# A change to a kernel

A Trainium2 kernel in raw Bass. Each change is traced through the code before it is run; then its result is given, and at the end why.

## The inputs

From the reference program:

~~~python
kernel_name = 'mk_gps_d1_gnn_r8_2e20fa'
~~~

The reference program's inputs, by name, type and shape:

~~~text
x: float32 [12500, 256]
src: int32 [212500]
dst: int32 [212500]
edge_weight: float32 [212500]
L0_gnn_W1: float32 [256, 256]
L0_gnn_b1: float32 [256]
L0_gnn_W2: float32 [256, 256]
L0_gnn_b2: float32 [256]
L0_gnn_eps: float32 [1]
L0_mix_w_qkv: float32 [768, 256, 5]
L0_mix_bn_gamma: float32 [768]
L0_mix_bn_beta: float32 [768]
L0_mix_w_dw: float32 [768, 1, 5]
L0_mix_w_pw: float32 [768, 32, 1]
L0_mix_w_res: float32 [256, 512, 1]
L0_mix_b_res: float32 [256]
L0_ffn_attention_mask: float32 [8, 1, 1, 512]
L0_ffn_wr: float32 [256, 1]
L0_ffn_br: float32 [1]
L0_ffn_w1: float32 [256, 1024]
L0_ffn_b1: float32 [1024]
L0_ffn_w2: float32 [1024, 256]
L0_ffn_b2: float32 [256]
~~~

## The kernel

This version passes the check below. Parts that the changes do not touch are left out, as marked.

~~~python
from contextlib import ExitStack
import numpy as np
import concourse.bass as bass
from concourse import mybir
ALU = mybir.AluOpType
ACT = mybir.ActivationFunctionType
F32 = mybir.dt.float32
I32 = mybir.dt.int32
AX_X = mybir.AxisListType.X
P = 128
D = 256
C = 2
QC = 6
HID = 1024
HC = HID // P
RING = 12
G = 7
LN_EPS = 1e-5
TINY = 1e-18
BALL = float(np.float32(1.0 - 1e-5))
AMAX = float(np.arctanh(np.float64(np.float32(1.0 - 1e-5))))
ATT_EPS = 1e-15
BIG = 1.0e6
LOWEST = -3.0e38
class Link:
    def __init__(self, eng, sem, per, i):
        self.eng, self.sem, self.per, self.n, self.i = eng, sem, per, 0, i
    def __call__(self, ins):
        self.n += 1
        ins.then_inc(self.sem, 1)
        self.eng.wait_ge(self.sem, self.i * self.per + self.n)
    def close(self):
        assert self.n == self.per, (self.n, self.per)
def build(nc, a, out):
    x, src, dst, ew = a["x"], a["src"], a["dst"], a["edge_weight"]
    N, E = x.shape[0], src.shape[0]
    NT = -(-N // P)
    NS = NT // 2
    LAST = N - (NT - 1) * P
    ET = -(-E // P)
    EC = -(-ET // P)
    FULL, TAIL = E // P, E % P
    SLOTS = -(-E // (NT * P)) + 1
    STEP_SLOTS = 2 * SLOTS
    TURNS = STEP_SLOTS // RING
    TW = EC * P + SLOTS
    TOP = N // 2 - 1
    QT = -(-TOP // P)
    QW = QT + (QT % 2)
    assert NT % (2 * G) == 0 and STEP_SLOTS % RING == 0 and TAIL
    with ExitStack() as ctx:
        def sb(name, shape, dt=F32):
            return ctx.enter_context(nc.sbuf_tensor(name, shape, dt))
        def psum(name, shape, dt=F32):
            return ctx.enter_context(nc.psum_tensor(name, shape, dt))
        def sem(name):
            return ctx.enter_context(nc.semaphore(name))
        def dram(name, shape, dt=F32):
            return nc.dram_tensor(name, shape, dt, kind="Internal").ap()
# ... lines 60 to 64 left out
        h0T = resident[:, :].rearrange("p (c n) -> p c n", c=C)
# ... lines 66 to 95 left out
        h0_sums = sb("h0_sums", [P, C, NT])
        route_w = sb("route_w", [P, NT])
        work = sb("work", [P, 10688])
        def view(base, at, *shape):
            n = 1
            for s in shape:
                n *= s
            v = base[:, at:at + n]
            if len(shape) == 2:
                v = v.rearrange("p (a b) -> p a b", b=shape[1])
            if len(shape) == 3:
                v = v.rearrange("p (a b c) -> p a b c", b=shape[1], c=shape[2])
            return v
# ... lines 109 to 153 left out
            def load(dst_ap, src_ap):
                act.dma_start(dst_ap, src_ap).then_inc(params_landed, 16)
# ... lines 156 to 190 left out
        N_CONST = 9
        def counted(eng, s, reg, by=1):
            eng.wait_ge(s, eng.snap(reg, min_val=1, max_val=1 << 20))
            eng.reg_add(reg, reg, by)
# ... lines 195 to 230 left out
        def tables_tensor(pe):
            pe.wait_ge(consts_ready, N_CONST)
            pe.wait_ge(ends_ready, 1)
            for k in range(2):
                nc.tensor.transpose(banks[k][0:EC, 0:P], ends[:, k, :], ident[:, :]).then_inc(ends_turned, 1)
            for k in range(3 * EC):
                if k < 2:
                    pe.wait_ge(ends_out, k + 1)
                if k >= 3:
                    pe.wait_ge(table_col, k - 2)
                nc.tensor.transpose(banks[k % 3][:, 0:P], rows[:, k // EC, k % EC, :], ident[:, :]
                                    ).then_inc(row_turned, 1)
        xb = [view(work, 1792 * h, G, D) for h in range(2)]
        hb = [view(work, 3584 + 1792 * h, G, D) for h in range(2)]
        st = [view(work, 7168 + 200 * h, 200) for h in range(2)]
        x_landed = [sem(f"x_landed{h}") for h in range(2)]
        xlast_clear, s0_ready = sem("xlast_clear"), sem("s0_ready")
        xn_ready, xn_stored = sem("xn_ready"), [sem(f"xn_stored{h}") for h in range(2)]
        ln_in, ln_out, h0_ready = sem("ln_in"), sem("ln_out"), sem("h0_ready")
        h0_turned, h0T_ready, gram_used = sem("h0_turned"), sem("h0T_ready"), sem("gram_used")
        gram_done = sem("gram_done")
        norm_link = sem("norm_link")
        NG = NT // G
        qkv_flat = qkv[:, :, :, :, :].rearrange("p a b c d -> p a (b c d)")
        turn_bank = [banks[0][:, 0:D], banks[1][:, 0:D], banks[2][:, 0:D], banks[3][:, 0:D],
                     qkv_flat[:, 0, 0:D], qkv_flat[:, 1, 0:D], qkv_flat[:, 2, 0:D]]
        gram = banks[4]
        NORM_LINKS = 9
        var_ready, rsqrt_seed = sem("var_ready"), sem("rsqrt_seed")
        act_norm_link = sem("act_norm_link")
        def norm_cols(h):
            pair = [view(st[h], 56 + 16 * q, 2, 8)[:, :, 0:G] for q in range(3)]
            return pair + [st[h][:, 104 + 8 * q:104 + 8 * q + G] for q in range(4)]
        def newton(v, link, y, x_, t):
            link(v.tensor_tensor(t, y, y, ALU.mult))
            link(v.scalar_tensor_tensor(t, t, -0.5, x_, ALU.mult, ALU.mult))
            link(v.scalar_tensor_tensor(y, t, 1.5, y, ALU.add, ALU.mult))
        def node_rows(t, first, n):
            if isinstance(first, int):
                r = t[first * P:(first + n) * P, :]
            else:
                r = t[bass.ds(first * P, n * P), :]
            return r.rearrange("(t p) d -> p t d", p=P)
        def norm_sync(sp):
            def load(g, h):
                sp.dma_start(xb[h], node_rows(x, g * G, G)).then_inc(x_landed[h], 16)
            def store(g, h):
                sp.wait_ge(xn_ready, g + 1)
                sp.dma_start(node_rows(xn_dram, g * G, G), xb[h]).then_inc(xn_stored[h], 16)
            load(0, 0)
            load(1, 1)
            with sp.Fori(0, NG // 2 - 2) as u:
                for h in range(2):
                    store(u * 2 + h, h)
                sp.wait_ge(h0_ready, u * (2 * G) + 2 * G)
                for h in range(2):
                    sp.wait_ge(xn_stored[h], u * 16 + 16)
                    load(u * 2 + (h + 2), h)
            for h in range(2):
                store(NG - 4 + h, h)
            sp.wait_ge(xn_stored[0], 16 * (NG // 2 - 1))
            sp.wait_ge(h0_ready, (NG - 3) * G)
            load(NG - 2, 0)
            sp.wait_ge(xn_stored[1], 16 * (NG // 2 - 1))
            sp.wait_ge(h0_ready, (NG - 2) * G)
            sp.dma_start(xb[1][:, 0:G - 1], node_rows(x, (NG - 1) * G, G - 1)).then_inc(x_landed[1], 16)
            sp.wait_ge(xlast_clear, 1)
            sp.dma_start(xb[1][0:LAST, G - 1], x[(NT - 1) * P:N, :]).then_inc(x_landed[1], 16)
            store(NG - 2, 0)
            store(NG - 1, 1)
        stats_ready = sem("stats_ready")
        def norm_vector(dve, stats_turn):
            v = nc.vector
            def step(g, h, landed):
                link = Link(dve, norm_link, NORM_LINKS, g)
                stats = view(st[h], 0, G, 6)
                mv = view(st[h], 42, G, 2)
                var, y, t, num, den, ln, s0 = norm_cols(h)
                dve.wait_ge(x_landed[h], landed)
                for k in range(G - 1):
                    v.bn_stats(stats[:, k], xb[h][:, k])
                v.bn_stats(stats[:, G - 1], xb[h][:, G - 1]).then_inc(stats_ready, 1)
                counted(dve, stats_ready, stats_turn)
                for k in range(G - 1):
                    v.bn_aggr(mv[:, k], stats[:, k])
                link(v.bn_aggr(mv[:, G - 1], stats[:, G - 1]))
                v.tensor_scalar(var[:, 0], mv[:, :, 1], LN_EPS, None, ALU.add)
                v.tensor_scalar(var[:, 1], mv[:, :, 1], TINY, None, ALU.add).then_inc(var_ready, 1)
                dve.wait_ge(rsqrt_seed, g + 1)
                newton(v, link, y, var, t)
                for k in range(G):
                    ins = v.tensor_scalar(xb[h][:, k], xb[h][:, k], mv[:, k, 0:1], y[:, 0, k:k + 1],
                                          ALU.subtract, ALU.mult)
                ins.then_inc(xn_ready, 1)
                v.tensor_tensor(t[:, 0], var[:, 1], y[:, 1], ALU.mult)
                link(v.tensor_tensor(t[:, 1], var[:, 0], y[:, 0], ALU.mult))
                v.scalar_tensor_tensor(num, t[:, 0], float(D) ** 0.5, y[:, 0], ALU.mult, ALU.mult)
                link(v.scalar_tensor_tensor(s0, t[:, 1], float(D) ** -0.5, y[:, 1], ALU.mult, ALU.mult))
                link(v.tensor_scalar(num, num, 1e-15, BALL, ALU.max, ALU.min))
                link(v.tensor_scalar(den, num, -1.0, 1.0, ALU.mult, ALU.add))
                link(v.reciprocal(den, den))
                v.scalar_tensor_tensor(num, num, 1.0, den, ALU.add, ALU.mult).then_inc(ln_in, 1)
                dve.wait_ge(ln_out, g + 1)
                v.scalar_tensor_tensor(s0, ln, 0.5, s0, ALU.mult, ALU.mult).then_inc(s0_ready, 1)
                link.close()
            with dve.Fori(0, NG // 2 - 1) as u:
                step(u * 2, 0, u * 16 + 16)
                step(u * 2 + 1, 1, u * 16 + 16)
            dve.wait_ge(xn_stored[1], 16 * (NG // 2 - 1))
            dve.wait_ge(h0_ready, (NG - 2) * G)
            v.memset(xb[1][:, G - 1], 0.0).then_inc(xlast_clear, 1)
            step(NG - 2, 0, 16 * (NG // 2))
            step(NG - 1, 1, 16 * (NG // 2 + 1))
        def norm_scalar(act):
            turned = act.alloc_register("turned")
            act.reg_mov(turned, 1)
            with act.Fori(0, NG // 2) as u:
                for h in range(2):
                    g = u * 2 + h
                    var, y, t, num, den, ln, s0 = norm_cols(h)
                    link = Link(act, act_norm_link, 1, g)
                    act.wait_ge(var_ready, g + 1)
                    link(nc.scalar.activation(t, var, ACT.Ln))
                    nc.scalar.activation(y, t, ACT.Exp, scale=-0.5).then_inc(rsqrt_seed, 1)
                    link.close()
                    act.wait_ge(ln_in, g + 1)
                    nc.scalar.activation(ln, num, ACT.Ln).then_inc(ln_out, 1)
                    act.wait_ge(s0_ready, g + 1)
                    act.wait_ge(gram_used, u * (2 * G) + h * G)
                    for k in range(G):
                        nc.scalar.activation(hb[h][:, k], xb[h][:, k], ACT.Copy, scale=s0[:, k:k + 1]
                                             ).then_inc(h0_ready, 1)
                    for k in range(G):
                        counted(act, h0_turned, turned)
                        t = g * G + k
                        for c in range(C):
                            ins = nc.scalar.activation(h0T[:, c, bass.ds(t * P, P)], turn_bank[k][:, c * P:(c + 1) * P],
                                                       ACT.Copy, accum_out=h0_sums[:, c, bass.ds(t, 1)])
                        ins.then_inc(h0T_ready, 1)
        def norm_tensor(pe):
            for b in range(4):
                nc.tensor.matmul(gram[:, b * P:(b + 1) * P], zeros[:, :], zeros[:, :], start=(b == 0), stop=False,
                                 skip_group_check=True)
            def step(g, h, first):
                for k in range(G):
                    pe.wait_ge(h0_ready, g * G + (k + 1))
                    if not first:
                        pe.wait_ge(h0T_ready, g * G + (k + 1 - G))
                    for c in range(C):
                        ins = nc.tensor.transpose(turn_bank[k][:, c * P:(c + 1) * P], hb[h][:, k, c * P:(c + 1) * P],
                                                  ident[:, :])
                    ins.then_inc(h0_turned, 1)
                    for c in range(C):
                        ins = nc.tensor.matmul(gram[:, c * D:(c + 1) * D], hb[h][:, k, c * P:(c + 1) * P], hb[h][:, k],
                                               start=False, stop=False, skip_group_check=True)
                    ins.then_inc(gram_used, 1)
            step(0, 0, True)
            step(1, 1, False)
            with pe.Fori(1, NG // 2) as u:
                step(u * 2, 0, False)
                step(u * 2 + 1, 1, False)
            nc.tensor.matmul(gram[:, 0:P], zeros[:, :], zeros[:, :], start=False, stop=True,
                             skip_group_check=True).then_inc(gram_done, 1)
# ... lines 394 to 400 left out
        def bn_scalar(act):
            link = Link(act, act_bn_link, 1, 0)
            act.wait_ge(bn_var_ready, 1)
            link(nc.scalar.activation(bn_t[:, 40:46], bn_t[:, 16:22], ACT.Ln))
            nc.scalar.activation(bn_y, bn_t[:, 40:46], ACT.Exp, scale=-0.5).then_inc(bn_seed, 1)
        act_bn_link = sem("act_bn_link")
        gw_banks = [[banks[0][:, :], banks[1][:, 0:D]], [banks[2][:, :], banks[3][:, 0:D]]]
        def bn_vector(dve):
# ... lines 409 to 411 left out
            for h in range(2):
                dve.wait_ge(xn_stored[h], 16 * (NG // 2))
            dve.wait_ge(h0T_ready, NT)
            dve.wait_ge(gram_used, NT)
            link(v.tensor_reduce(mean, h0_sums[:, :, :], AX_X, ALU.add))
            v.tensor_scalar(mean, mean, 1.0 / N, None, ALU.mult)
# ... lines 418 to 441 left out
        def bn_tensor(pe):
            pe.wait_ge(gram_read, 1)
            pe.wait_ge(params_landed, 16 * n_params)
            pe.wait_ge(h0T_ready, NT)
            for c in range(C):
                for part, (o, n) in enumerate(((0, 512), (512, 256))):
# ... lines 448 to 514 left out
        mix_link, tail_link = sem("mix_link"), sem("tail_link")
        def after(eng, s, v):
            if not (isinstance(v, int) and v <= 0):
                eng.wait_ge(s, v)
        def row_range(t, first, n):
            return t[bass.ds(first, n), :] if not isinstance(first, int) else t[first:first + n, :]
        def remainder(eng, t, body):
            lo = eng.value_load(bounds[0:1, bass.ds(t * 3 + 1, 1)], min_val=0, max_val=ET + SLOTS)
            hi = eng.value_load(bounds[0:1, bass.ds(t * 3 + 2, 1)], min_val=0, max_val=ET)
            with eng.If(lo < hi):
                with eng.Fori(lo, hi) as m:
                    body(m)
        def main_sync(sp):
            def load_xn(i, h):
                after(sp, sup_ready, i * 2 + (h - 1))
                sp.dma_start(xnin[h], row_range(xn_dram, i * (2 * P) + h * P, P)).then_inc(xnin_landed[h], 16)
            def load_x(j, h, n=P):
                after(sp, out_ready, j * 2)
                sp.dma_start(xin[h][:n], row_range(x, j * (2 * P) + h * P, n)).then_inc(xin_landed[h], 16)
            def store(j, h, n=P):
                sp.wait_ge(out_ready, j * 2 + (h + 1))
                sp.dma_start(row_range(pair_dram, j * (2 * P) + h * P, P), pair[h].rearrange("p a d -> p (a d)")
                             ).then_inc(pair_stored[h], 16)
                sp.dma_start(row_range(out, j * (2 * P) + h * P, n), pair[h][:n, 0]).then_inc(base_stored[h], 16)
            sp.wait_ge(bn_ready, 1)
            load_xn(0, 0)
            load_xn(0, 1)
            with sp.Fori(1, NS) as i:
                load_xn(i, 0)
                load_x(i - 1, 0)
                load_xn(i, 1)
                load_x(i - 1, 1)
                store(i - 1, 0)
                store(i - 1, 1)
            load_x(NS - 1, 0)
            load_x(NS - 1, 1, LAST)
            store(NS - 1, 0)
            store(NS - 1, 1, LAST)
        def main_pool(pool):
            pool.wait_ge(table_col, 3 * EC)
            pool.wait_ge(bounds_landed, 16)
            for h in range(2):
                pool.wait_ge(xn_stored[h], 16 * (NG // 2))
            turn, rem = pool.alloc_register("turn_p"), pool.alloc_register("rem_p")
            stage = pool.alloc_register("stage_p")
            pool.reg_mov(stage, 1)
            pool.reg_mov(turn, 1)
            pool.reg_mov(rem, 1)
            def rem_body(m):
                counted(pool, rem_ready, rem)
                nc.gpsimd.indirect_dma_start(out=rem_msg[:, :], out_offset=None, in_=xn_dram[:, :],
                                             in_offset=bass.IndirectOffsetOnAxis(ap=rem_src[:, :], axis=0)
                                             ).then_inc(rem_landed, 16)
            with pool.Fori(0, NS) as i:
                for h in range(2):
                    counted(pool, staged, stage)
                    for k in range(SLOTS):
                        q = (h * SLOTS + k) % RING
                        counted(pool, slot_used, turn)
                        nc.gpsimd.indirect_dma_start(
                            out=msg[q][:, :], out_offset=None, in_=xn_dram[:, :],
                            in_offset=bass.IndirectOffsetOnAxis(ap=src_stage[h][:, k:k + 1], axis=0)
                        ).then_inc(msg_landed[q], 16)
                    remainder(pool, i * 2 + h, rem_body)
        def main_scalar(act):
            s = nc.scalar
            def mix_norms(i, h):
                act.wait_ge(s2_done, i * 2 + (h + 1))
                after(act, om_ready, i * 2 + h)
                s.activation(sq_ts[0], qkv[:, :, :, 0, :].rearrange("p r i c -> p (r i) c"),
                             ACT.Square, accum_out=nsq[h][:, 0:1])
                s.activation(sq_ts[1], qkv[:, :, :, 1, :].rearrange("p r i c -> p (r i) c"),
                             ACT.Square, accum_out=nsq[h][:, 1:2])
                s.activation(rk, qkv[:, 1].rearrange("p i s c -> p (i s c)"), ACT.Relu).then_inc(nsq_ready, 1)
            def mix_s_seed(i, h, link):
                act.wait_ge(tot_ready, i * 2 + (h + 1))
                link(s.activation(s_t[h], nsq[h], ACT.Ln))
                s.activation(s_y[h], s_t[h], ACT.Exp, scale=-0.5).then_inc(s_seed, 1)
            def mix_v(i, h):
                act.wait_ge(s_ready, i * 2 + (h + 1))
                s.activation(vs, qkv[:, 2].rearrange("p i s c -> p (i s c)"), ACT.Identity, scale=s_col[h],
                             bias=att_eps_col).then_inc(vs_ready, 1)
            def mix_n3(i, h, link):
                act.wait_ge(om_ready, i * 2 + (h + 1))
                link(s.activation(sq_om, om, ACT.Square, accum_out=n3sq[h]))
                link(s.activation(n3_t[h], n3sq[h], ACT.Ln, bias=tiny_col))
                s.activation(n3_y[h], n3_t[h], ACT.Exp, scale=-0.5).then_inc(n3_ready, 1)
            def mix_outT(i, h):
                act.wait_ge(om_turned, i * 2 + (h + 1))
                after(act, ft_done, i * 2 + h)
                s.activation(outT.rearrange("p c n -> p (c n)"), banks[2 if h == 0 else 1][:, :], ACT.Copy
                             ).then_inc(outT_ready, 1)
            def mix_n4(i, h):
                act.wait_ge(ft_read, i * 2 + (h + 1))
                return s.activation(sq_ft[h], ft[h], ACT.Square, accum_out=n4sq[:, h:h + 1])
            def mix_n4_seed(i, link):
                link(mix_n4(i, 1))
                link(s.activation(n4_t, n4sq, ACT.Ln, bias=tiny_col))
                s.activation(n4_y, n4_t, ACT.Exp, scale=-0.5).then_inc(n4_ready, 1)
            def mix_exp(i):
                act.wait_ge(n4c_ready, i + 1)
                s.activation(e4, n4, ACT.Exp, scale=-2.0).then_inc(th_ready, 1)
            def tail_var_seed(j, link):
                act.wait_ge(var2_ready, j + 1)
                link(s.activation(tail_t, tail_var, ACT.Ln))
                s.activation(tail_y, tail_t, ACT.Exp, scale=-0.5).then_inc(var2_seed, 1)
            def tail_supT(j, h):
                act.wait_ge(sup_turned, j * 2 + (h + 1))
                after(act, w1_done, j)
                s.activation(supT[:, :, h * P:(h + 1) * P], banks[h][:, 0:D].rearrange("p (c n) -> p c n", c=C),
                             ACT.Copy).then_inc(supT_ready, 1)
            def tail_g1(j):
                act.wait_ge(w1_done, j + 1)
                after(act, w2_done, j * 2)
                for c in range(C):
                    ins = s.activation(gT[:, c], banks[2][:, c * D:(c + 1) * D], ACT.Relu, bias=b1_col[:, c:c + 1])
                ins.then_inc(g1_ready, 1)
            def step(i, j):
                mix = Link(act, act_mix_link, 8, i)
                tail = Link(act, act_tail_link, 1, j)
                after(act, s2_done, i * 2)
                for q in range(3):
                    act.wait_ge(h1_done, i * 3 + (q + 1))
                    for e in range(2):
                        k = 2 * q + e
                        ins = s.activation(h2T[:, k], banks[q][:, e * D:(e + 1) * D], ACT.Relu,
                                           scale=bn_a[:, k:k + 1], bias=bn_b[:, k:k + 1])
                    ins.then_inc(h2_ready, 1)
                if j is not None:
                    tail_supT(j, 0)
                    tail_supT(j, 1)
                mix_norms(i, 0)
                if j is not None:
                    tail_g1(j)
                mix_s_seed(i, 0, mix)
                mix_v(i, 0)
                mix_n3(i, 0, mix)
                if j is not None:
                    tail_var_seed(j, tail)
                mix_norms(i, 1)
                mix_outT(i, 0)
                mix_s_seed(i, 1, mix)
                mix_v(i, 1)
                mix_n3(i, 1, mix)
                mix_n4(i, 0)
                mix_outT(i, 1)
                mix_n4_seed(i, mix)
                mix_exp(i)
                mix.close()
            act.wait_ge(bn_ready, 1)
            step(0, None)
            with act.Fori(1, NS) as i:
                step(i, i - 1)
            tail_supT(NS - 1, 0)
            tail_supT(NS - 1, 1)
            tail_g1(NS - 1)
            tail_var_seed(NS - 1, Link(act, act_tail_link, 1, NS - 1))
        MIX_LINKS, TAIL_LINKS = 31, 13
        def main_vector(dve, stats_turn):
            v = nc.vector
            rem = dve.alloc_register("rem_v")
            dve.reg_mov(rem, 1)
            def one_hot(dst_ap, h, m):
                return v.tensor_scalar(dst_ap, iota_t[h][:, :], dstT[:, bass.ds(m, 1)], ewT[:, bass.ds(m, 1)],
                                       ALU.is_equal, ALU.mult)
            def start_tile(i, h):
                t = i * 2 + h
                lo = dve.value_load(bounds[0:1, bass.ds(t * 3, 1)], min_val=0, max_val=ET)
                after(dve, slot_used, i * STEP_SLOTS + h * SLOTS)
                v.tensor_scalar(iota_t[h][:, :], iota[:, :], tile_col[:, bass.ds(t, 1)], None, ALU.add
                                ).then_inc(iota_ready, 1)
                v.tensor_scalar(src_stage[h][:, :], srcT[:, bass.ds(lo, SLOTS)], 0.0, None, ALU.add
                                ).then_inc(staged, 1)
                return lo
            def edge(i, k, lo):
                dve.wait_ge(slot_used, i * STEP_SLOTS + (k + 1))
                if k % SLOTS == 0:
                    dve.wait_ge(iota_ready, i * 2 + (k // SLOTS + 1))
                one_hot(sel[k % RING][:, :], k // SLOTS, lo + k % SLOTS).then_inc(sel_ready, 1)
            def rem_edges(i, h):
                def body(m):
                    dve.wait_ge(rem_used, dve.snap(rem, min_val=1, max_val=1 << 20))
                    v.tensor_scalar(rem_src[:, :], srcT[:, bass.ds(m, 1)], 0.0, None, ALU.add)
                    one_hot(rem_sel[:, :], h, m).then_inc(rem_ready, 1)
                    dve.reg_add(rem, rem, 1)
                remainder(dve, i * 2 + h, body)
            def mix_norms(i, h, link):
                dve.wait_ge(nsq_ready, i * 2 + (h + 1))
                v.tensor_reduce(sumk[h], rk.rearrange("p (g d) -> p g d", d=32), AX_X, ALU.add)
                link(v.scalar_tensor_tensor(nsq[h][:, 1:2], nsq[h][:, 0:1], TINY, nsq[h][:, 1:2], ALU.add, ALU.add))
                v.tensor_scalar(nsq[h][:, 0:1], nsq[h][:, 0:1], TINY, None, ALU.add).then_inc(tot_ready, 1)
            def mix_scale(i, h, link):
                dve.wait_ge(s_seed, i * 2 + (h + 1))
                newton(v, link, s_y[h], nsq[h], s_t[h])
                link(v.tensor_scalar(s_y[h], s_y[h], AMAX, 1.0, ALU.mult, ALU.min))
                v.tensor_tensor(s_col[h], s_y[h][:, 0:1], s_y[h][:, 1:2], ALU.min).then_inc(s_ready, 1)
# ... lines 711 to 723 left out
            def mix_c(i, h, link):
                dve.wait_ge(n3_ready, i * 2 + (h + 1))
                newton(v, link, n3_y[h], n3sq[h], n3_t[h])
                link(v.tensor_tensor(n3_t[h], s_col[h], s_col[h], ALU.mult))
                link(v.scalar_tensor_tensor(c_col[h], n3_y[h], AMAX, n3_t[h], ALU.mult, ALU.min))
            def mix_ft(i, h):
                dve.wait_ge(ft_done, i * 2 + (h + 1))
                v.scalar_tensor_tensor(ft[h], banks[0 if h == 0 else 2][:, 0:D], c_col[h], bres_row[:, :],
                                       ALU.mult, ALU.add).then_inc(ft_read, 1)
            def mix_n4(i, link):
                dve.wait_ge(n4_ready, i + 1)
                newton(v, link, n4_y, n4sq, n4_t)
                v.tensor_tensor(n4, n4sq, n4_y, ALU.mult).then_inc(n4c_ready, 1)
            def mix_f(i, link):
                dve.wait_ge(th_ready, i + 1)
                link(v.tensor_scalar(n4_t, e4, 1.0, None, ALU.add))
                v.tensor_scalar(e4, e4, -1.0, 1.0, ALU.mult, ALU.add)
                link(v.reciprocal(n4_t, n4_t))
                link(v.tensor_tensor(e4, e4, n4_t, ALU.mult))
                link(v.scalar_tensor_tensor(f4, e4, BALL, n4_y, ALU.min, ALU.mult))
            def take_sup(i, h):
                dve.wait_ge(agg_done, i * 2 + (h + 1))
                dve.wait_ge(xnin_landed[h], i * 16 + 16)
                after(dve, sup_turned, i * 2 + (h - 1))
                v.scalar_tensor_tensor(sup[h], xnin[h], eps1_col, agg[h][:, 0:D], ALU.mult, ALU.add
                                       ).then_inc(sup_ready, 1)
            def combine(j, h, link):
# ... lines 751 to 755 left out
                link(v.scalar_tensor_tensor(x2b[h], ft[h], f_col[h], u_row, ALU.mult, ALU.add))
                v.bn_stats(tail_stats[h], x2b[h]).then_inc(stats_ready, 1)
                if isinstance(j, int):
                    dve.wait_ge(stats_ready, NG + 2 * j + h + 1)
                else:
                    counted(dve, stats_ready, stats_turn)
                link(v.bn_aggr(tail_mv[:, h], tail_stats[h]))
            def tail_variance(j):
                v.tensor_scalar(tail_var, tail_mv[:, :, 1], LN_EPS, None, ALU.add).then_inc(var2_ready, 1)
            def tail_rstd(j, link):
                dve.wait_ge(var2_seed, j + 1)
                newton(v, link, tail_y, tail_var, tail_t)
            def tail_out(j, h, link):
                after(dve, pair_stored[h], j * 16)
                after(dve, base_stored[h], j * 16)
                link(v.tensor_scalar(pair[h][:, 1], x2b[h], tail_mv[:, h, 0:1], tail_y[:, h:h + 1], ALU.subtract, ALU.mult))
                v.tensor_tensor_reduce(u_row, pair[h][:, 1], wr_row[:, :], 1.0, 0.0, ALU.mult, ALU.add, tail_acc[:, h:h + 1])
                link(v.tensor_tensor(pair[h][:, 0], x2b[h], pair[h][:, 1], ALU.add))
                v.tensor_scalar(route_w[:, bass.ds(j * 2 + h, 1)], tail_acc[:, h:h + 1], br_col, None, ALU.add
                                ).then_inc(out_ready, 1)
            def step(i, j):
                mix = Link(dve, mix_link, MIX_LINKS, i)
                tail = Link(dve, tail_link, TAIL_LINKS, j)
                for k in range(STEP_SLOTS):
                    if k % SLOTS == 0:
                        lo = start_tile(i, k // SLOTS)
                    edge(i, k, lo)
                    if k % SLOTS == SLOTS - 1:
                        rem_edges(i, k // SLOTS)
                    if j is not None:
                        if k == 1:
                            take_sup(j, 1)
                        if k == 14:
                            combine(j, 0, tail)
                        if k == 15:
                            combine(j, 1, tail)
                            tail_variance(j)
                        if k == 17:
                            tail_rstd(j, tail)
                            tail_out(j, 0, tail)
                            tail_out(j, 1, tail)
                            tail.close()
                    for h, at in ((0, 8), (1, 16)):
                        if k == at:
                            mix_norms(i, h, mix)
                        if k == at + 2:
                            mix_scale(i, h, mix)
                        if k == at + 4:
                            mix_out(i, h, mix)
                        if k == at + 7:
                            mix_c(i, h, mix)
                    if k == 21:
                        take_sup(i, 0)
                    if k == 22:
                        mix_ft(i, 0)
                    if k == 28:
                        mix_ft(i, 1)
                    if k == 31:
                        mix_n4(i, mix)
                    if k == 33:
                        mix_f(i, mix)
                mix.close()
            step(0, None)
            with dve.Fori(1, NS) as i:
                step(i, i - 1)
            take_sup(NS - 1, 1)
            tail = Link(dve, tail_link, TAIL_LINKS, NS - 1)
            combine(NS - 1, 0, tail)
            combine(NS - 1, 1, tail)
            tail_variance(NS - 1)
            tail_rstd(NS - 1, tail)
            tail_out(NS - 1, 0, tail)
            tail_out(NS - 1, 1, tail)
            tail.close()
        def main_tensor(pe):
            te = nc.tensor
            rem = pe.alloc_register("rem_t")
            pe.reg_mov(rem, 1)
            def edge(i, k):
                h, q = k // SLOTS, k % RING
                if k % SLOTS == 0:
                    after(pe, sup_ready, i * 2 + (h - 1))
                pe.wait_ge(sel_ready, i * STEP_SLOTS + (k + 1))
                pe.wait_ge(msg_landed[q], i * (16 * TURNS) + 16 * (k // RING + 1))
                te.matmul(agg[h][:, 0:D], sel[q][:, :], msg[q][:, :], start=(k % SLOTS == 0), stop=False,
                          skip_group_check=True).then_inc(slot_used, 1)
            def end_tile(i, h):
                def body(m):
                    r = pe.snap(rem, min_val=1, max_val=1 << 20)
                    pe.wait_ge(rem_ready, r)
                    pe.wait_ge(rem_landed, r * 16)
                    te.matmul(agg[h][:, 0:D], rem_sel[:, :], rem_msg[:, :], start=False, stop=False,
                              skip_group_check=True).then_inc(rem_used, 1)
                    pe.reg_add(rem, rem, 1)
                remainder(pe, i * 2 + h, body)
                te.matmul(agg[h][:, 0:1], zeros[:, :], zeros[:, 0:1], start=False, stop=True,
                          skip_group_check=True).then_inc(agg_done, 1)
            def mix_h1(i, q):
                after(pe, ft_read if q != 1 else outT_ready, i * 2 - (1 if q == 0 else 0))
                for e in range(2):
                    k = 2 * q + e
                    for c in range(C):
                        ins = te.matmul(banks[q][:, e * D:(e + 1) * D], wqkvT[:, c, k * P:(k + 1) * P],
                                        h0T[:, c, bass.ds(i * (2 * P), 2 * P)], start=(c == 0), stop=(c == C - 1))
                ins.then_inc(h1_done, 1)
            def mix_qkv(i, h):
                pe.wait_ge(h2_ready, i * 3 + 3)
                after(pe, v_read, i * 2 + h)
                for k in range(QC):
                    lhs = h2T[:, k, h * P:(h + 1) * P]
                    te.transpose(qkv[:, k // 2, k % 2, 0, :], lhs, ident[:, :])
                    ins = te.matmul(qkv[:, k // 2, k % 2, 1, :], lhs, mixW[:, k, :], start=True, stop=True)
                ins.then_inc(s2_done, 1)
            def mix_outT(i, j, h):
                pe.wait_ge(om_ready, i * 2 + (h + 1))
                if h == 0 and j is not None:
                    pe.wait_ge(g1_ready, j + 1)
                if h == 1 and j is not None:
                    pe.wait_ge(w2_read, j * 2 + 2)
                for c in range(4):
                    ins = te.transpose(banks[2 if h == 0 else 1][:, c * P:(c + 1) * P], om[:, c * P:(c + 1) * P],
                                       ident[:, :])
                ins.then_inc(om_turned, 1)
            def mix_ft(i, j, h):
                pe.wait_ge(outT_ready, i * 2 + (h + 1))
                if h == 0 and j is not None:
                    pe.wait_ge(w2_read, j * 2 + 1)
                for c in range(4):
                    ins = te.matmul(banks[0 if h == 0 else 2][:, 0:D], outT[:, c], wresT[:, c],
                                    start=(c == 0), stop=(c == 3))
                ins.then_inc(ft_done, 1)
            def tail_supT(j, h):
                pe.wait_ge(sup_ready, j * 2 + (h + 1))
                if isinstance(j, int) and j == NS - 1:
                    pe.wait_ge(ft_read, 2 * NS)
                    pe.wait_ge(outT_ready, 2 * NS)
                else:
                    pe.wait_ge(h2_ready, j * 3 + (4 + h))
                for c in range(C):
                    ins = te.transpose(banks[h][:, c * P:(c + 1) * P], sup[h][:, c * P:(c + 1) * P], ident[:, :])
                ins.then_inc(sup_turned, 1)
            def tail_w1(j):
                pe.wait_ge(supT_ready, j * 2 + 2)
                if not (isinstance(j, int) and j == NS - 1):
                    pe.wait_ge(h2_ready, j * 3 + 6)
                for m in range(C):
                    for c in range(C):
                        ins = te.matmul(banks[2][:, m * D:(m + 1) * D], w1T[:, c, m * P:(m + 1) * P], supT[:, c],
                                        start=(c == 0), stop=(c == C - 1))
                ins.then_inc(w1_done, 1)
            def tail_w2(j, h):
                pe.wait_ge(g1_ready, j + 1)
                for c in range(C):
                    ins = te.matmul(banks[h][:, 0:D], gT[:, c, h * P:(h + 1) * P], w2T[:, c],
                                    start=(c == 0), stop=(c == C - 1))
                ins.then_inc(w2_done, 1)
            def step(i, j):
                for k in range(STEP_SLOTS):
                    edge(i, k)
                    if k % SLOTS == SLOTS - 1:
                        end_tile(i, k // SLOTS)
                    if k < 3:
                        mix_h1(i, k)
                    if j is not None:
                        if k in (3, 4):
                            tail_supT(j, k - 3)
                        if k == 8:
                            tail_w1(j)
                        if k in (11, 12):
                            tail_w2(j, k - 11)
                    if k == 6:
                        mix_qkv(i, 0)
                    if k == 14:
                        mix_qkv(i, 1)
                    if k == 16:
                        mix_outT(i, j, 0)
                    if k == 19:
                        mix_ft(i, j, 0)
                    if k == 23:
                        mix_outT(i, j, 1)
                    if k == 26:
                        mix_ft(i, j, 1)
            pe.wait_ge(bn_ready, 1)
            te.matmul(agg[0][:, 0:1], zeros[:, :], zeros[:, 0:1], start=True, stop=True).then_inc(slot_used, RING)
            te.matmul(agg[0][:, 0:1], zeros[:, :], zeros[:, 0:1], start=True, stop=True).then_inc(rem_used, 1)
            step(0, None)
            with pe.Fori(1, NS) as i:
                step(i, i - 1)
            tail_supT(NS - 1, 0)
            tail_supT(NS - 1, 1)
            tail_w1(NS - 1)
            tail_w2(NS - 1, 0)
            tail_w2(NS - 1, 1)
        BITS = 31
        at = lambda n, w: resident[:, n:n + w]
        wm, vv, flag, gt, eq, pre, incl, selm = (at(100 * q, NT) for q in range(8))
        rank_i, r_i, q_i = (at(800 + 100 * q, NT).bitcast(I32) for q in range(3))
        r_f, q_f, tok = (at(1100 + 100 * q, NT) for q in range(3))
        bits = at(1400, BITS).bitcast(I32)
        bits_f = at(1460, BITS)
        col = [at(1440 + q, 1) for q in range(12)]
        cnt, cge, sgn, kcol, thresh, need, part = col[:7]
        m_i, cand_i, inc_i = (c.bitcast(I32) for c in col[7:10])
        p_col = col[10]
        hot_r = [at(1500 + 128 * q, P) for q in range(2)]
# ... lines 961 to 968 left out
        def only_nodes(pool, dst_ap, src_ap):
            return nc.gpsimd.affine_select(out=dst_ap, in_=src_ap, compare_op=ALU.is_ge, fill=LOWEST, base=N - 1,
                                           pattern=[[-P, NT]], channel_multiplier=-1)
        def route_pool(pool):
            pool.wait_ge(h1_done, 3 * NS)
            for b in range(BITS):
                nc.gpsimd.memset(bits[:, b:b + 1], 1 << (BITS - 1 - b))
            nc.gpsimd.iota(p_col, [[0, 1]], base=0, channel_multiplier=1, allow_small_or_imprecise_dtypes=True
                           ).then_inc(route_consts, 1)
            pool.wait_ge(out_ready, 2 * NS)
            only_nodes(pool, wm, route_w[:, :]).then_inc(wm_ready, 1)
            pool.wait_ge(v_scaled, 1)
            only_nodes(pool, vv, vv).then_inc(vv_ready, 1)
        def ranks(v, link, counts):
            link(v.tensor_copy(pre, counts[:, 0:NT]))
            link(v.tensor_tensor_scan(incl, ones[:, 0:NT], counts[:, P:P + NT], 0.0, ALU.mult, ALU.add))
            link(v.tensor_tensor(pre, pre, incl, ALU.add))
            link(v.tensor_tensor(pre, pre, counts[:, P:P + NT], ALU.subtract))
        def route_vector(dve):
# ... lines 988 to 1028 left out
            with dve.Fori(0, NS) as i:
                for h in range(2):
                    dve.wait_ge(hot_used, i * 2 + (h + 1))
                    v.tensor_scalar(hot_r[h], iota[:, :], r_f[:, bass.ds(i * 2 + h, 1)], None, ALU.is_equal)
                    v.tensor_scalar(hot_q[h], iota[:, 0:QW], q_f[:, bass.ds(i * 2 + h, 1)],
                                    tok[:, bass.ds(i * 2 + h, 1)], ALU.is_equal, ALU.mult).then_inc(hot_ready, 1)
            dve.wait_ge(ids_done, 1)
            v.tensor_copy(ids, banks[3][:, 0:QW]).then_inc(ids_ready, 1)
# ... lines 1037 to 1062 left out
        GN = QW // 2
        ROWS_LAST = TOP - (QT - 1) * P
# ... lines 1065 to 1086 left out
        N_FFN_PARAMS = 4
        def ffn_load(act):
            act.wait_ge(h1_done, 3 * NS)
            for d, s_ in ((fw1, a["ffn_w1"].rearrange("(c p) h -> p c h", p=P)),
                          (fw2, a["ffn_w2"].rearrange("(c p) d -> p c d", p=P)),
                          (fb2_row, a["ffn_b2"].partition_broadcast(P)), (fb1, a["ffn_b1"])):
                act.dma_start(d, s_).then_inc(ffn_params, 16)
        def ffn_pool(pool):
# ... lines 1095 to 1097 left out
            def gather(g, f):
                if isinstance(g, int):
                    pool.wait_ge(ids_staged, g + 1)
                else:
                    counted(pool, ids_staged, stage)
                for j in range(2):
                    nc.gpsimd.indirect_dma_start(
                        out=pairs[f][j].rearrange("p a d -> p (a d)"), out_offset=None, in_=pair_dram[:, :],
                        in_offset=bass.IndirectOffsetOnAxis(ap=id_stage[f][:, j:j + 1], axis=0)
                    ).then_inc(pair_landed[f], 16)
            def scatter(g, f, tiles=2, n=P):
                if isinstance(g, int):
                    pool.wait_ge(y_ready, g + 1)
                else:
                    counted(pool, y_ready, done)
                for j in range(tiles):
                    nc.gpsimd.indirect_dma_start(
                        out=out[:, :], out_offset=bass.IndirectOffsetOnAxis(ap=id_stage[f][:n, j:j + 1], axis=0),
                        in_=o_row[f][j][:n], in_offset=None).then_inc(scattered[f], 16)
# ... lines 1117 to 1120 left out
            gather(1, 1)
            pool.reg_mov(stage, 3)
            with pool.Fori(0, (GN - 3) // 2) as u:
                for f in range(2):
                    scatter(u * 2 + f, f)
                    gather(u * 2 + f, f)
            scatter(GN - 3, 0)
            gather(GN - 1, 0)
            scatter(GN - 2, 1)
            scatter(GN - 1, 0, tiles=1, n=ROWS_LAST)
            pool.wait_ge(scattered[0], 32 * (GN // 2) + 16)
            pool.wait_ge(scattered[1], 32 * (GN // 2))
        def ffn_scalar(act):
            s = nc.scalar
            def turned(g, f):
                act.wait_ge(x_turned, g + 1)
                after(act, hid_done, g * 4 - 4)
                s.activation(xT[f].rearrange("p c n -> p (c n)"), banks[0][:, :], ACT.Copy).then_inc(xT_ready, 1)
            def hidden(g):
                after(act, y_done, g)
                for q in range(4):
                    act.wait_ge(hid_done, g * 4 + (q + 1))
                    for e in range(2):
                        k = 2 * q + e
                        ins = s.activation(hT[:, k], hid_banks[q][:, e * D:(e + 1) * D], ACT.Gelu_apprx_tanh,
                                           bias=fb1[:, k:k + 1])
                    ins.then_inc(hid_read, 1)
            act.wait_ge(ffn_params, 16 * N_FFN_PARAMS)
            turned(0, 0)
            with act.Fori(0, GN // 2) as u:
                for f in range(2):
                    hidden(u * 2 + f)
                    turned(u * 2 + (f + 1), 1 - f)
            hidden(GN - 1)
        def ffn_vector(dve):
            v = nc.vector
            def stage(g, f):
                if not (isinstance(g, int) and g < 2):
                    dve.wait_ge(scattered[f], g * 16 - 16 * f)
                v.tensor_copy(id_stage[f], ids[:, bass.ds(g * 2, 2)]).then_inc(ids_staged, 1)
            def weigh(g, f):
                dve.wait_ge(pair_landed[f], g * 16 + (32 - 16 * f))
                link = Link(dve, w_link, 2, g)
                for j in range(2):
                    link(v.tensor_tensor_reduce(w_dump, pairs[f][j][:, 1], wr_row[:, :], 1.0, 0.0, ALU.mult, ALU.add,
                                                w_sel[f][:, j:j + 1]))
                v.tensor_scalar(w_sel[f], w_sel[f], br_col, None, ALU.add).then_inc(w_ready, 1)
            def result(g, f):
                dve.wait_ge(y_done, g + 1)
                dve.wait_ge(w_ready, g + 1)
                for j in range(2):
                    ins = v.tensor_tensor(y_row[f][j], y_bank[:, j * D:(j + 1) * D], fb2_row, ALU.add)
                ins.then_inc(y_read, 1)
                dve.wait_ge(y_read, g + 1)
                for j in range(2):
                    ins = v.scalar_tensor_tensor(o_row[f][j], y_row[f][j], w_sel[f][:, j:j + 1], pairs[f][j][:, 0],
                                                 ALU.mult, ALU.add)
                ins.then_inc(y_ready, 1)
# ... lines 1179 to 1181 left out
            weigh(0, 0)
            with dve.Fori(0, (GN - 3) // 2) as u:
                for f in range(2):
                    g = u * 2 + f
# ... lines 1186 to 1195 left out
        def ffn_tensor(pe):
            te = nc.tensor
            def turn(g, f):
                pe.wait_ge(pair_landed[f], g * 16 + (32 - 16 * f))
                after(pe, xT_ready, g)
                for c in range(C):
                    for j in range(2):
                        ins = te.transpose(banks[0][:, (c * 2 + j) * P:(c * 2 + j + 1) * P],
                                           pairs[f][j][:, 1, c * P:(c + 1) * P], ident[:, :])
                ins.then_inc(x_turned, 1)
            def hidden(g, f):
                pe.wait_ge(xT_ready, g + 1)
                for q in range(4):
                    after(pe, hid_read, g * 4 + (q - 3))
                    for e in range(2):
                        k = 2 * q + e
                        for c in range(C):
                            ins = te.matmul(hid_banks[q][:, e * D:(e + 1) * D], fw1[:, c, k * P:(k + 1) * P], xT[f][:, c],
                                            start=(c == 0), stop=(c == C - 1))
                    ins.then_inc(hid_done, 1)
            def project(g):
                pe.wait_ge(hid_read, g * 4 + 4)
                after(pe, y_read, g)
                for j in range(2):
                    for k in range(HC):
                        ins = te.matmul(y_bank[:, j * D:(j + 1) * D], hT[:, k, j * P:(j + 1) * P], fw2[:, k],
                                        start=(k == 0), stop=(k == HC - 1))
                ins.then_inc(y_done, 1)
# ... lines 1224 to 1239 left out
        def _(sp):
            tables_sync(sp)
            norm_sync(sp)
            main_sync(sp)
        @block.gpsimd
        def _(pool):
            tables_pool(pool)
            main_pool(pool)
            route_pool(pool)
            ffn_pool(pool)
        @block.scalar
        def _(act):
            params_act(act)
            norm_scalar(act)
            bn_scalar(act)
            main_scalar(act)
            ffn_load(act)
            ffn_scalar(act)
        @block.vector
        def _(dve):
            tables_vector(dve)
            stats_turn = dve.alloc_register("stats_turn")
            dve.reg_mov(stats_turn, 1)
            norm_vector(dve, stats_turn)
            bn_vector(dve)
            main_vector(dve, stats_turn)
            route_vector(dve)
            ffn_vector(dve)
        @block.tensor
        def _(pe):
            tables_tensor(pe)
            norm_tensor(pe)
            bn_tensor(pe)
            main_tensor(pe)
            route_tensor(pe)
            ffn_tensor(pe)
def kernel(**inputs):
    import concourse.bacc as bacc
    from concourse.bass_utils import run_bass_kernel_spmd
    A = {k: np.ascontiguousarray(v) for k, v in inputs.items()}
    def roles(w, axis):
        s = w.shape
        w = w.reshape(s[:axis] + (8, 3, 32) + s[axis + 1:])
        return np.swapaxes(w, axis, axis + 1).reshape(s)
# ... lines 1284 to 1302 left out
    for name, arr in laid.items():
        arr = np.ascontiguousarray(arr)
        arrays["in_" + name] = arr
        args[name] = nc.dram_tensor("in_" + name, arr.shape, mybir.dt.from_np(arr.dtype), kind="ExternalInput").ap()
    out = nc.dram_tensor("out", A["x"].shape, F32, kind="ExternalOutput").ap()
# ... lines 1308 to 1311 left out
~~~

## The check

Each version is built for the chip and then run in the instruction-level simulator with its race detector on. The run must end, and the outputs must be finite and agree with the reference within bounds. A version can fail by a data race, a semaphore race, a deadlock, NaN or inf, wrong values, a read of memory that it has not written, or a refusal by the build. The simulator fills memory that was never written with NaN and refuses most reads of bytes that still belong to an earlier tile.

## Change 1, to the kernel above

~~~diff
--- before.py
+++ after.py
@@ -310,7 +310,10 @@
                 for k in range(G - 1):
                     v.bn_stats(stats[:, k], xb[h][:, k])
                 v.bn_stats(stats[:, G - 1], xb[h][:, G - 1]).then_inc(stats_ready, 1)
-                counted(dve, stats_ready, stats_turn)
+                if isinstance(g, int):
+                    dve.wait_ge(stats_ready, g + 1)
+                else:
+                    counted(dve, stats_ready, stats_turn)
                 for k in range(G - 1):
                     v.bn_aggr(mv[:, k], stats[:, k])
                 link(v.bn_aggr(mv[:, G - 1], stats[:, G - 1]))
@@ -344,29 +347,33 @@
         def norm_scalar(act):
             turned = act.alloc_register("turned")
             act.reg_mov(turned, 1)
-            with act.Fori(0, NG // 2) as u:
+            def step(g, h, used):
+                var, y, t, num, den, ln, s0 = norm_cols(h)
+                link = Link(act, act_norm_link, 1, g)
+                act.wait_ge(var_ready, g + 1)
+                link(nc.scalar.activation(t, var, ACT.Ln))
+                nc.scalar.activation(y, t, ACT.Exp, scale=-0.5).then_inc(rsqrt_seed, 1)
+                link.close()
+                act.wait_ge(ln_in, g + 1)
+                nc.scalar.activation(ln, num, ACT.Ln).then_inc(ln_out, 1)
+                act.wait_ge(s0_ready, g + 1)
+                if used is not None:
+                    act.wait_ge(gram_used, used)
+                for k in range(G):
+                    nc.scalar.activation(hb[h][:, k], xb[h][:, k], ACT.Copy, scale=s0[:, k:k + 1]
+                                         ).then_inc(h0_ready, 1)
+                for k in range(G):
+                    counted(act, h0_turned, turned)
+                    for c in range(C):
+                        ins = nc.scalar.activation(h0T[:, c, bass.ds((g * G + k) * P, P)],
+                                                   turn_bank[k][:, c * P:(c + 1) * P],
+                                                   ACT.Copy, accum_out=h0_sums[:, c, bass.ds(g * G + k, 1)])
+                    ins.then_inc(h0T_ready, 1)
+            step(0, 0, None)
+            step(1, 1, None)
+            with act.Fori(1, NG // 2) as u:
                 for h in range(2):
-                    g = u * 2 + h
-                    var, y, t, num, den, ln, s0 = norm_cols(h)
-                    link = Link(act, act_norm_link, 1, g)
-                    act.wait_ge(var_ready, g + 1)
-                    link(nc.scalar.activation(t, var, ACT.Ln))
-                    nc.scalar.activation(y, t, ACT.Exp, scale=-0.5).then_inc(rsqrt_seed, 1)
-                    link.close()
-                    act.wait_ge(ln_in, g + 1)
-                    nc.scalar.activation(ln, num, ACT.Ln).then_inc(ln_out, 1)
-                    act.wait_ge(s0_ready, g + 1)
-                    act.wait_ge(gram_used, u * (2 * G) + h * G)
-                    for k in range(G):
-                        nc.scalar.activation(hb[h][:, k], xb[h][:, k], ACT.Copy, scale=s0[:, k:k + 1]
-                                             ).then_inc(h0_ready, 1)
-                    for k in range(G):
-                        counted(act, h0_turned, turned)
-                        t = g * G + k
-                        for c in range(C):
-                            ins = nc.scalar.activation(h0T[:, c, bass.ds(t * P, P)], turn_bank[k][:, c * P:(c + 1) * P],
-                                                       ACT.Copy, accum_out=h0_sums[:, c, bass.ds(t, 1)])
-                        ins.then_inc(h0T_ready, 1)
+                    step(u * 2 + h, h, u * (2 * G) + (h - 1) * G)
         def norm_tensor(pe):
             for b in range(4):
                 nc.tensor.matmul(gram[:, b * P:(b + 1) * P], zeros[:, :], zeros[:, :], start=(b == 0), stop=False,
@@ -539,13 +546,16 @@
             sp.wait_ge(bn_ready, 1)
             load_xn(0, 0)
             load_xn(0, 1)
-            with sp.Fori(1, NS) as i:
+            def step(i):
                 load_xn(i, 0)
                 load_x(i - 1, 0)
                 load_xn(i, 1)
                 load_x(i - 1, 1)
                 store(i - 1, 0)
                 store(i - 1, 1)
+            step(1)
+            with sp.Fori(2, NS) as i:
+                step(i)
             load_x(NS - 1, 0)
             load_x(NS - 1, 1, LAST)
             store(NS - 1, 0)
@@ -663,7 +673,8 @@
                 mix.close()
             act.wait_ge(bn_ready, 1)
             step(0, None)
-            with act.Fori(1, NS) as i:
+            step(1, 0)
+            with act.Fori(2, NS) as i:
                 step(i, i - 1)
             tail_supT(NS - 1, 0)
             tail_supT(NS - 1, 1)
@@ -816,7 +827,9 @@
                         mix_f(i, mix)
                 mix.close()
             step(0, None)
-            with dve.Fori(1, NS) as i:
+            step(1, 0)
+            dve.reg_mov(stats_turn, NG + 3)
+            with dve.Fori(2, NS) as i:
                 step(i, i - 1)
             take_sup(NS - 1, 1)
             tail = Link(dve, tail_link, TAIL_LINKS, NS - 1)
@@ -939,7 +952,8 @@
             te.matmul(agg[0][:, 0:1], zeros[:, :], zeros[:, 0:1], start=True, stop=True).then_inc(slot_used, RING)
             te.matmul(agg[0][:, 0:1], zeros[:, :], zeros[:, 0:1], start=True, stop=True).then_inc(rem_used, 1)
             step(0, None)
-            with pe.Fori(1, NS) as i:
+            step(1, 0)
+            with pe.Fori(2, NS) as i:
                 step(i, i - 1)
             tail_supT(NS - 1, 0)
             tail_supT(NS - 1, 1)
@@ -1147,7 +1161,10 @@
                     ins.then_inc(hid_read, 1)
             act.wait_ge(ffn_params, 16 * N_FFN_PARAMS)
             turned(0, 0)
-            with act.Fori(0, GN // 2) as u:
+            for g in range(2):
+                hidden(g)
+                turned(g + 1, 1 - g)
+            with act.Fori(1, GN // 2) as u:
                 for f in range(2):
                     hidden(u * 2 + f)
                     turned(u * 2 + (f + 1), 1 - f)
~~~

### Trace

1. Hunks in order.
 - norm_vector `step`: with a Python int `g`, the wait on `stats_ready` becomes `g + 1` instead of the register `stats_turn`.
 - norm_scalar: the body becomes `step(g, h, used)`, groups 0 and 1 are peeled, and the loop runs from u = 1. The `gram_used` wait changes from `u*(2G) + h*G` to `u*(2G) + (h-1)*G`, and is absent for the two peeled groups. It touches hb, h0T, h0_sums, turn_bank.
 - main_sync: i = 1 is peeled (xnin, xin, pair stores).
 - main_scalar: `step(1, 0)` is peeled.
 - main_vector: `step(1, 0)` is peeled, then `dve.reg_mov(stats_turn, NG + 3)`.
 - main_tensor: `step(1, 0)` is peeled.
 - ffn_scalar: g = 0 and 1 are peeled, and the loop runs from u = 1.

2. stats_ready in the norm phase. The register starts at 1. The loop `dve.Fori(0, NG // 2 - 1)` runs NG-2 groups, and `counted` waits 1, 2, ..., NG-2, leaving the register at NG-1. Then `step(NG - 2, 0, ...)` waits `g + 1` = NG-1 and `step(NG - 1, 1, ...)` waits NG. Each group adds one increment, so these are exactly the counts that its own last bn_stats reaches. The register is now two behind the semaphore. Does anything read it stale?

3. `combine` is the next user. In `step(0, None)` it is not called. In `step(1, 0)`, j = 0 is an int, so the printed branch is `dve.wait_ge(stats_ready, NG + 2 * j + h + 1)`: NG+1 for h = 0 and NG+2 for h = 1. The increments so far are NG, then NG+1, then NG+2, which match. The stale register is not read. Then `reg_mov(stats_turn, NG + 3)`; the first loop trip is i = 2, j = 1, h = 0, needing NG + 2 + 0 + 1 = NG+3. Next is NG+4. At the last loop trip j = NS-2, h = 1, the register is NG + 2(NS-2) + 2 = NG+2NS-2. The epilogue's j = NS-1 waits NG+2NS-1 and NG+2NS. The series is complete. `counted` goes through `snap`, so no value cached from before the reg_mov is used. Lines 751-755 of combine are left out; nothing is claimed about them.

4. gram_used, the one wait that is really weakened. `hb[h]` has two buffers; group g writes `hb[g % 2]`, last read by PE in group g-2. PE increments `gram_used` on the last gram matmul of each k, so group g-2 is finished at (g-1)*G.
 - g = 2 (u = 1, h = 0): the wait is 14 - 7 = 7, all of group 0, right for hb[0].
 - g = 3: 14 + 0 = 14, groups 0 and 1, right for hb[1].
 - g = NG-1: (NG/2-1)*14 + 0 = (NG-2)*G, covering group NG-3.
 The transposes that also read hb come before the gram matmul of the same k on PE, and the Trainium skill says matmuls complete in program order, so the increment covers them too.

5. Groups 0 and 1 without a wait. Group 0 formerly waited for 0, which ordered nothing. Group 1 waited for 7; hb[1] has no earlier norm-phase reader. Could hb[1]'s bytes, work columns 5376 to 7167, still be read by the table phase? The views used there are left out, so only the ordering can be checked. Before group 1, ACT passes `counted(act, h0_turned, turned)` for seven counts in group 0. Those come from PE instructions issued after all of tables_tensor. ACT also waits `s0_ready` 2 from DVE, after tables_vector. PE and DVE uses are therefore ordered before. Pool and DMA uses cannot be seen.

6. Did another access lean on the stronger wait? xb reuse is held by `h0_ready` on SP, for instance group 2 loads only after `h0_ready` 14. The columns of `st[h]`, among them the s0 that ACT reads, are rewritten by DVE only after `x_landed`, which follows that load. turn_bank[k] is rewritten by PE after `h0T_ready` ≥ (g-1)*G + k + 1, and read by ACT after the next `h0_turned` count. For g = 1, k = 0: h0T_ready ≥ 1, meaning ACT's copy of bank 0 for group 0. None of these mentions gram_used. gram bank 4 is written by PE alone here, and bn_vector still waits `gram_used` NT.

7. Progress there. Weakening waits cannot make a cycle. The `turned` register begins at 1, advances 7 per group through the peeled groups, reaching 15 at loop entry, where g = 2, k = 0 needs 15. Link for g = 0 and 1 waits 1 and 2 on `act_norm_link`, then u*2+h+1 = 3 on; these continue. The `t` that formerly was rebound to a tile number is now only the column view; indexes use `(g * G + k)` directly, the same values. `bass.ds` with an int start already occurs in `step(0, None)`, as in `h0T[:, c, bass.ds(i * (2 * P), 2 * P)]`.

8. main_sync with i = 1. `load_xn(1, 0)` waits sup_ready 1, `load_x(0, 0)` skips a wait for zero through `after`, `load_xn(1, 1)` waits sup_ready 2, and the stores wait out_ready 1 and 2. Rows are 256:384, 0:128, 384:512, 128:256 by int slices in `row_range`. The loop then starts at i = 2 with sup_ready 3. Each trip appears once and in the old order. The dropped waits had value 0, so no ordering is lost.

9. main_scalar, `step(1, 0)`. mix waits begin at 8+1; tail waits 0+1. `after(act, s2_done, 2)`, h1_done 4, 5, 6; tail_supT waits sup_turned 1 and 2; w1_done 0 skips; tail_g1 waits w1_done 1. At i = 2: tail base 1, mix base 16. All continue.

10. main_vector, `step(1, 0)`. `take_sup(0, 1)`: sup_turned wait 0 skips, agg_done 2, xnin_landed[1] 16. `take_sup(1, 0)`: sup_turned 1, xnin_landed[0] 32. tail_out's store waits are 0 for j = 0, correctly nothing to wait for. `tail.close()` sees 13 links as before; the int branch of combine adds no link.

11. main_tensor, `step(1, 0)`. The int tests are the danger: `isinstance(j, int) and j == NS - 1`. With j = 0 and NS a multiple of 7 (NT divisible by 14), this is false, so tail_supT waits h2_ready 4 and 5, and tail_w1 waits 6, the loop's formulas at j = 0. mix_h1(1, q) waits ft_read 1, outT_ready 2, ft_read 2. msg_landed[q] is 16*TURNS + 16*(k//RING + 1). mix_outT waits w2_read 2 and g1_ready 1. These equal the loop's first trip. Pool keeps its own loop and counts by register, so it is independent of the peeling.

12. Registers: a second unrolled step adds value_loads for bounds on DVE and PE. Their lifetimes end within the step, and `step(0, None)` already has the same outside a loop. A shortage is not indicated by any printed line, though the allocator's limits are not stated.

13. ffn_scalar. turned(0,0); hidden(0), turned(1, 1) with hid_done 0 skipped since xT[1] is new; hidden(1), turned(2, 0) with hid_done 4, all of PE's reads of xT[0] for group 0. Loop u = 1: hidden(2), turned(3, 1), hidden(3), turned(4, 0). The last trip ends at turned(GN-1), then hidden(GN-1). Buffer `1 - g` for g = 0, 1 agrees with `1 - f`. Y waits are g, unchanged.

14. Weighing. The peelings keep each count and order; the register handover at NG+3 fits. The riskiest new access is ACT's earlier write of hb[h], closed by `u * (2 * G) + (h - 1) * G` = (g-1)*G, which is group g-2's last matmul. What remains is unseen use of `work` by the tables and the builder's register budget. The forecast is that it passes.

Verdict before the run: it passes the check (chance of passing: 90 in 100).

### Result

The version passed the check.

## Why change 1 passed

A near version failed with a data race:

~~~text
RaceCondition: Single-core race (core 0)
READ(work) without proper synchronization with prior op WRITE(work) which is DVE instruction #809, but this READ is only synchronized with DVE instructions through #808.
Prior Instruction I-3697 : DVE BNStats wait:S[tail_link]>=R[DVE_tmp_3694] out=[dt.float32@work_set+9376:[[10688, 128], [1, 6]]] in=[dt.float32@work_set+7424:[[10688, 128], [1, 256]]]  update:S[stats_ready]++1
Current Instruction I-3702 : DVE BNStatsAggregate out=[dt.float32@work_set+9360:[[10688, 128], [1, 2]]] in=[dt.float32@work_set+9376:[[10688, 128], [1, 6]]]  update:S[tail_link]++1
Prior Instruction Traceback:
  File
~~~

From that version to this one:

~~~diff
--- before.py
+++ after.py
@@ -311,5 +311,8 @@
                     v.bn_stats(stats[:, k], xb[h][:, k])
                 v.bn_stats(stats[:, G - 1], xb[h][:, G - 1]).then_inc(stats_ready, 1)
-                counted(dve, stats_ready, stats_turn)
+                if isinstance(g, int):
+                    dve.wait_ge(stats_ready, g + 1)
+                else:
+                    counted(dve, stats_ready, stats_turn)
                 for k in range(G - 1):
                     v.bn_aggr(mv[:, k], stats[:, k])
@@ -826,4 +829,5 @@
             step(0, None)
             step(1, 0)
+            dve.reg_mov(stats_turn, NG + 3)
             with dve.Fori(2, NS) as i:
                 step(i, i - 1)
~~~

The easiest place to break is the register `stats_turn`, which carries the `stats_ready` count from the norm phase into the main loop.

In `combine` the int branch waits `NG + 2 * j + h + 1` and leaves the register alone; only `counted` advances it. The peeled `step(1, 0)` takes the int branch and adds two increments, bringing the semaphore to NG+2. The first loop trip, with j = 1, must wait NG+3.

In the near version all NG norm groups went through `counted`, so the register stood at NG+1 when the loop began. Each loop wait was then two low and could be met before the bn_stats just issued had finished. The message fits: BNStats I-3697 updates `stats_ready`, and BNStatsAggregate I-3702 reads the same `work` columns, synchronized only through #808. I-3697 waits on a register value, so the pair likely lies in the loop.

`dve.reg_mov(stats_turn, NG + 3)` restores the count. The added norm branch waits NG-1 and NG, the values `counted` would have used. By the code, the register move alone would do (not run).

The rule comes from the Trainium skill's VectorE page and from the message: same-engine program order does not make a read after a write safe; here, with BNStatsAggregate issued right after BNStats, the semaphore wait between them must include that BNStats's own increment.

On a chip. No chip run of this version is shown, and a pass in the simulator leaves that open.

The trace in hindsight. The forecast was right. Step 3 decided it: it follows the int waits NG+1 and NG+2, then the register from NG+3 to NG+2NS-2, then the epilogue's NG+2NS-1 and NG+2NS, and all recount.

Step 2 is false in "two behind the semaphore": the register holds NG-1 and the semaphore reaches NG, so it is one behind the semaphore and two behind the next wait, NG+1.

Step 10's 13 tail links rest partly on unprinted lines of `combine`; step 5's other users of `work` and step 12's register budget were left open. The pass settles that the build accepts the registers and that no race was detected on `work`. Step 14 ranked the `hb` write as riskiest; the near run points to the register handover.

To carry over. When a loop trip is peeled and its int branch waits on a constant while the loop waits on a running register, check that the register enters the loop at the count its first wait needs: here NG+3, one above the NG+2 that the peeled increments reach.
